# A change to a kernel

A Trainium2 kernel in raw Bass. Each change is traced through the code before it is run; then its result is given, and at the end why.

## The inputs

The reference program's inputs, by name, type and shape:

~~~text
L0_attn_x: float32 [16, 256, 128]
L0_attn_W_in: float32 [128, 512]
L0_attn_conv_w: float32 [4, 1, 256]
L0_attn_conv_b: float32 [256]
L0_attn_W_x: float32 [256, 96]
L0_attn_W_dt: float32 [64, 256]
L0_attn_b_dt: float32 [256]
L0_attn_A_log: float32 [256, 16]
L0_attn_D: float32 [256]
L0_attn_W_out: float32 [256, 128]
L0_ffn_gate_w: float32 [128, 64]
L0_ffn_gate_b: float32 [64]
L0_ffn_w1: float32 [64, 128, 512]
L0_ffn_b1: float32 [64, 512]
L0_ffn_w2: float32 [64, 512, 128]
L0_ffn_b2: float32 [64, 128]
~~~

## The kernel

This version passes the check below. Parts that the changes do not touch are left out, as marked.

~~~python
import concourse.bass as bass
from concourse import mybir
from contextlib import ExitStack
FP = mybir.dt.float32
BF = mybir.dt.bfloat16
I32 = mybir.dt.int32
U32 = mybir.dt.uint32
ALU = mybir.AluOpType
ACT = mybir.ActivationFunctionType
P = 128
T = 4096
D = 128
NI = T // P
E = 64
CAP = 64
H = 512
HC = H // P
# ... lines 18 to 21 left out
BS, SEQ = 16, 256
C2 = 2
NS = 16
DTR = 64
KC = 4
CH = 512
NQ = T // CH
# ... lines 29 to 32 left out
NCG = C2 * P // CW
# ... lines 34 to 58 left out
                  zeroed=16 * K, x_psum=PAIRS, xt=PAIRS, h_psum=PAIRS, hs=PAIRS, ht_psum=PAIRS, hb=PAIRS,
                  hT=PAIRS, y_psum=PAIRS, yo=PAIRS, gdiag=K * NI // 4 * 3, sum=8, x=8, x4=K * 8)
def macaron(nc, x_in, W_in, conv_w, conv_b, W_x, W_dt, b_dt, A_log, D_w, W_out,
            gate_w, gate_b, w1, b1, w2, b2, out):
    ctx = ExitStack()
    with ctx:
        def sb(name, shape, dt=FP):
            return ctx.enter_context(nc.sbuf_tensor(name, shape, dt))
        xn_dram = [nc.dram_tensor(f"xn_dram{f}", [T, D], FP).ap() for f in range(2)]
        y_dram = [nc.dram_tensor(f"y_dram{f}", [K * T, D], FP).ap() for f in range(2)]
        c_dram = nc.dram_tensor("c_dram", [NQ, NS, CH], FP).ap()
        dt_dram = nc.dram_tensor("dt_dram", [NQ, C2 * P, CH], FP).ap()
        b2_dram = nc.dram_tensor("b2_dram", [3, E, D], BF).ap()
        X = sb("X", [P, NI, D])
        R1 = sb("R1", [P, 4096])
        R2 = sb("R2", [P, 4096])
        BIG = sb("BIG", [P, 32768])
        ident = sb("ident", [P, P])
        zeros = sb("zeros", [P, 128])
        gw = sb("gw", [P, E])
# ... lines 79 to 85 stand in the diff
        Wdt = sb("Wdt", [DTR + 1, C2 * P])
        Wout = sb("Wout", [P, C2, D])
        An4 = sb("An4", [P, NCG, GS])
        fold64 = sb("fold64", [P, 64])
        fold32 = sb("fold32", [P, CW])
        state_more = sb("state_more", [P, 2, C2 * CH])
        stack = sb("stack", [P, T], BF)
        st = sb("st", [P, NI, 6])
        mv = sb("mv", [P, NI, 2])
        rstd = sb("rstd", [P, NI])
        nmr = sb("nmr", [P, NI])
        gate = sb("gate", [P, NI, K])
        gsum = sb("gsum", [P, NI])
        low = sb("low", [P, K, NI], BF)
        high = sb("high", [P, 1])
        earlier = sb("earlier", [P, P], BF)
        ones = sb("ones", [P, P], BF)
        one = sb("one", [1, P])
        ixb = sb("ixb", [P, K, NI], BF)
        ci = sb("ci", [P, PAIRS], I32)
        si = sb("si", [P, PAIRS], I32)
        gtmp = sb("gtmp", [P, 1])
        tok_idx = sb("tok_idx", [P, PAIRS], I32)
        row_idx = sb("row_idx", [P, PAIRS], I32)
# ... lines 110 to 113 left out
        ix8 = small[:, 896:1152].bitcast(U32).rearrange("p (i k) -> p i k", k=8)
        b2_rows = small[0:E, 1440:1440 + D]
        b2_parts = small[0:E, 1568:1568 + 3 * D // 2].bitcast(BF).rearrange("e (w d) -> e w d", w=3)
        b2_rest = small[0:E, 1760:1760 + D]
        code_sb = small[:, 1152:1152 + CAP]
        rf = small[:, 1280:1280 + 5 * PAIRS].rearrange("p (m j) -> p m j", m=5)
        XN = R1[:, :].rearrange("p (i d) -> p i d", d=D)
        XT = R2[:, :]
        wbuf = [BIG[:, 2048 * s:2048 * s + 2048] for s in range(RING)]
        wbuf += [R1[:, 2048:4096], state_more[:, :, :].rearrange("p u n -> p (u n)")]
        w1s = [w[:, 0:1024].rearrange("p (a h) -> p a h", a=2) for w in wbuf]
        w2s = [w[:, 1024:2048].rearrange("p (a c d) -> p a c d", a=2, c=HC) for w in wbuf]
        B0 = 2048 * RING
        V = R2[:, 0:3072].bitcast(BF).rearrange("p (k e i) -> p k e i", k=K, i=NI)
        mask = R2[:, 3072:3328].bitcast(BF).rearrange("p (e q) -> p e q", q=NQ)
        running = R2[:, 3328:3840].rearrange("p (e q) -> p e q", q=NQ)
        marks = BIG[:, B0:B0 + 1024].bitcast(BF).rearrange("p (e i) -> p e i", i=NI)
        prefix = BIG[:, B0 + 1024:B0 + 2048].bitcast(BF).rearrange("p (e i) -> p e i", i=NI)
        W = BIG[:, B0 + 2048:B0 + 8192].bitcast(BF)\
# ... lines 133 to 139 stand in the diff
        hb = [BIG[:, B1 + 1024 + 512 * u:B1 + 1536 + 512 * u] for u in range(2)]
        hT = [BIG[:, B1 + 2048 + 512 * u:B1 + 2560 + 512 * u].rearrange("p (c n) -> p c n", c=HC)
              for u in range(2)]
        xt = [BIG[:, B1 + 3072 + 128 * u:B1 + 3200 + 128 * u] for u in range(2)]
        yo = [BIG[:, B1 + 3328 + 128 * s:B1 + 3456 + 128 * s] for s in range(RING)]
        b2s = [BIG[0:3, B1 + 4352 + 128 * s:B1 + 4480 + 128 * s].bitcast(BF).rearrange("w (a d) -> w a d", a=2)
               for s in range(RING)]
        B2 = B1 + 4352 + 128 * RING
        iotaE = BIG[:, B2:B2 + 1024].bitcast(BF).rearrange("p (e i) -> p e i", i=NI)
        place = [BIG[:, c:c + 1024].bitcast(BF).rearrange("p (n i) -> p n i", i=NI)
                 for c in (B0, B0 + 1024, B1 + 3072)]
        assert B2 + 1024 <= 32768
        xg = [R1[:, 128 * s:128 * s + 128] for s in range(RING)]
        gdiag = [R2[:, :], BIG[:, B0:B0 + 4096], BIG[:, B0 + 4096:B0 + 8192]]
        YK = BIG[:, 0:K * 4096].rearrange("p (k i d) -> p k i d", k=K, d=D)
        dA = BIG[:, 0:6144].rearrange("p (u b g t) -> p u b g t", u=6, b=2, g=2)
        state = [BIG[:, 6144 + 1024 * u:7168 + 1024 * u] for u in range(3)]
        prod = [BIG[:, 9216 + 1024 * u:10240 + 1024 * u].rearrange("p (b g t) -> p b g t", b=2, g=2) for u in range(RP)]
        dB = [BIG[:, 16384 + 4096 * u:20480 + 4096 * u].rearrange("p (k n s) -> p k n s", k=4, n=NS) for u in range(2)]
        HH = [BIG[:, 24576 + 1024 * u:25600 + 1024 * u].rearrange("p (h t) -> p h t", h=C2) for u in range(2)]
        SG = [BIG[:, 26624 + 1024 * u:27648 + 1024 * u].rearrange("p (h t) -> p h t", h=C2) for u in range(3)]
        dtR = [w.rearrange("p (b t) -> p b t", b=2) for w in
               [BIG[:, 29696 + 512 * u:30208 + 512 * u] for u in range(6)] + [R1[:, 512 * u:512 * u + 512] for u in range(2)]]
        XTp = [R1[:, 1024 + 520 * u:1024 + 520 * u + 2 * 259].rearrange("p (b t) -> p b t", b=2) for u in range(2)]
# ... lines 164 to 167 left out
        DT, DTU = [state_more[:, u, :].rearrange("p (h t) -> p h t", h=C2) for u in range(2)]
        dT = [small[:, 1024 * u:1024 * u + 1024].rearrange("p (k c) -> p k c", k=4) for u in range(2)]
        ps = ctx.enter_context(nc.psum_tensor("ps", [P, 8, 512], FP))
        L = ps[:, 0:4, :].rearrange("p g (k e) -> p (g k) e", e=E)
        G = Sems(ctx, nc, "g")
        M = Sems(ctx, nc, "m")
# ... lines 174 to 180 left out
        def ln_vector(e, S, before_stats=None):
# ... lines 182 to 197 left out
            step(nc.vector.tensor_scalar(v, mv[:, :, 1], EPS, None, ALU.add))
            step(nc.vector.tensor_single_scalar(z.bitcast(I32), v.bitcast(I32), 1, ALU.arith_shift_right))
            step(nc.vector.tensor_scalar(rstd[:, :].bitcast(I32), z.bitcast(I32), -1.0, float(0x5F3759DF),
                                         ALU.mult, ALU.add))
            for k in range(3):
                step(nc.vector.tensor_tensor(y, rstd[:, :], rstd[:, :], ALU.mult))
                step(nc.vector.scalar_tensor_tensor(out=z, in0=y, scalar=-0.5, in1=v, op0=ALU.mult, op1=ALU.mult))
                step(nc.vector.scalar_tensor_tensor(out=rstd[:, :], in0=z, scalar=1.5, in1=rstd[:, :],
                                                    op0=ALU.add, op1=ALU.mult))
            step(nc.vector.scalar_tensor_tensor(out=nmr[:, :], in0=mv[:, :, 0], scalar=-1.0, in1=rstd[:, :],
                                                op0=ALU.mult, op1=ALU.mult))
        def ln_normalise(e, S):
            for i in range(NI):
                if i % 4 < 3:
                    nc.vector.tensor_scalar(XN[:, i, :], X[:, i, :], mv[:, i, 0:1], rstd[:, i:i + 1],
                                            ALU.subtract, ALU.mult).then_inc(S("normed"), 1)
        def ln_scalar(e, S, ST):
            e.wait_ge(*ST.at("rstd", STAT_TOTALS["rstd"]))
            for i in range(3, NI, 4):
                nc.scalar.activation(XN[:, i, :], X[:, i, :], ACT.Identity, bias=nmr[:, i:i + 1],
                                     scale=rstd[:, i:i + 1]).then_inc(S("normed_act"), 1)
# ... lines 219 to 226 left out
        def ln_copy(e, S, g):
            e.wait_ge(*S.at("transposed", g + 1))
            src = ps[:, 4 + g % 4, :].rearrange("d (k p) -> d k p", k=4)
            dst = XT.rearrange("d (i p) -> d i p", i=NI)[:, 4 * g:4 * g + 4, :]
# ... lines 231 to 238 left out
        def moe_sync(e, S, f):
# ... lines 240 to 272 left out
            if f == 0:
                for k in range(K):
                    e.dma_start(y_dram[0][k * T:(k + 1) * T, :].rearrange("(p i) d -> p i d", p=P),
                                zeros[:, :].unsqueeze(1).broadcast_to([P, 32, 128])).then_inc(S("zeroed"), 16)
# ... lines 277 to 286 left out
        def moe_scalar(e, S, LS, f):
# ... lines 288 to 292 left out
            for k in range(K):
                e.wait_ge(*S.at("V", k + 1))
                nc.scalar.activation(W[:, k, 0], V[:, k], ACT.Copy, scale=high[:, 0:1]).then_inc(S("WH"), 1)
# ... lines 296 to 308 left out
            def gate_diagonals(j, s, r):
                if s % 4 == 3:
                    return
                for k in range(K):
                    nc.scalar.activation(gdiag[k][:, bass.ds(P * j, P)], ident[:, :], ACT.Copy,
                                         scale=gate[:, bass.ds(j, 1), k]).then_inc(S("gdiag"), 1)
# ... lines 315 to 332 left out
        def moe_tensor(e, S, LS, f):
            def logits(g):
                e.wait_ge(*LS.at("xT", 2 * g + 2))
                for k in range(8):
                    i = 8 * g + k
                    last = nc.tensor.matmul(ps[:, g, E * k:E * k + E], XT[:, i * P:i * P + P], gw[:, :],
# ... lines 339 to 342 left out
            else:
                e.wait_ge(M("x"), NQ)
            for g in range(4):
                nc.tensor.matmul(ps[:, g, :], one[:, :], gb[:, :].unsqueeze(1).broadcast_to([1, 8, E]),
# ... lines 347 to 437 left out
        def moe_vector(e, S, LS, f, before_stats=None):
# ... lines 439 to 449 left out
            nc.vector.tensor_tensor(gate[:, :, :], m8[:, :, 0:K], m8[:, :, 0:1].broadcast_to([P, NI, K]),
# ... lines 451 to 453 left out
            for k in range(K):
                nc.vector.tensor_tensor(V[:, k], iotaE, ixb[:, k, :].unsqueeze(1).broadcast_to([P, E, NI]),
                                        ALU.is_equal).then_inc(S("V"), 1)
            for k in range(1, K):
# ... lines 458 to 460 left out
                nc.vector.tensor_tensor(marks, V[:, 0] if k == 1 else marks, V[:, k], ALU.add)\
                    .then_inc(S("marks"), 1)
            nc.vector.tensor_tensor(W[:, 0, 1], V[:, 0], low[:, 0, :].unsqueeze(1).broadcast_to([P, E, NI]),
                                    ALU.mult).then_inc(S("WL"), 1)
            e.wait_ge(*S.at("before", 1))
            e.wait_ge(*S.at("mask", 2))
            nc.vector.tensor_tensor_scan(running.rearrange("p e q -> p (e q)"), mask.rearrange("p e q -> p (e q)"),
                                         ps[:, 7, :], 0.0, ALU.mult, ALU.add).then_inc(S("running"), 1)
# ... lines 469 to 471 left out
            nc.vector.tensor_tensor(prefix_j[:, 0], ps[:, 4, :].rearrange("p (e q) -> p e q", q=NQ), running,
                                    ALU.add).then_inc(S("prefix"), 1)
            for j in range(1, 4):
                e.wait_ge(*S.at("prefix", j))
                nc.vector.tensor_tensor(prefix_j[:, j], prefix_j[:, j - 1], marks_j[:, j - 1], ALU.add)\
                    .then_inc(S("prefix"), 1)
            e.wait_ge(*S.at("prefix", 4))
            nc.vector.tensor_tensor(picked, V, prefix.unsqueeze(1).broadcast_to([P, K, E, NI]), ALU.mult)\
                .then_inc(S("picked"), 1)
            half = E // 2
            for n in range(6):
                e.wait_ge(*S.at("picked", n + 1))
                nc.vector.tensor_tensor(picked[:, :, 0:half], picked[:, :, 0:half], picked[:, :, half:2 * half],
                                        ALU.add).then_inc(S("picked"), 1)
                half //= 2
            e.wait_ge(*S.at("picked", 7))
            for k in range(K):
                nc.vector.tensor_tensor(place[k], iotaE, picked[:, k, 0:1, :].broadcast_to([P, CAP, NI]),
# ... lines 490 to 495 left out
            nc.vector.scalar_tensor_tensor(out=gate[:, :, :], in0=gate[:, :, :], scalar=0.5,
                                           in1=gsum[:, :].unsqueeze(2).broadcast_to([P, NI, K]),
                                           op0=ALU.mult, op1=ALU.mult).then_inc(S("gs"), 1)
# ... lines 499 to 505 left out
            base, tok, k32, row, empty = [rf[:, m, :] for m in range(5)]
# ... lines 507 to 511 left out
            nc.vector.tensor_scalar(base, high_part, float(NI), float(-NI), ALU.mult, ALU.add).then_inc(S("decode"), 1)
            e.wait_ge(*S.at("decode", 3))
            nc.vector.tensor_tensor(tok, base, si[:, :], ALU.add).then_inc(S("decode"), 1)
# ... lines 515 to 517 left out
            nc.vector.tensor_scalar(empty, high_part, 0.0, float(2 * K * T), ALU.is_equal, ALU.mult)\
                .then_inc(S("decode"), 1)
            e.wait_ge(*S.at("decode", 5))
            nc.vector.scalar_tensor_tensor(out=row, in0=k32, scalar=float(T // NI), in1=tok,
                                           op0=ALU.mult, op1=ALU.add).then_inc(S("decode"), 1)
            e.wait_ge(*S.at("decode", 8))
            nc.vector.tensor_tensor(row_idx[:, :], row, empty, ALU.add).then_inc(S("decode"), 1)
# ... lines 525 to 531 left out
            def bias1(j, s, r):
# ... lines 533 to 535 left out
                bias = b1T[:, bass.ds(2 * HC * j, 2 * HC)].unsqueeze(2).broadcast_to([P, 2 * HC, CAP])
                nc.vector.tensor_tensor(hb[s % 2].rearrange("p (c n) -> p c n", n=CAP),
                                        ps[:, 3 + s % 2, :].rearrange("p (c n) -> p c n", n=CAP), bias,
                                        ALU.add).then_inc(S("hb"), 1)
# ... lines 540 to 548 left out
        def moe_residual(e, S, f, g):
            i = 4 * g + 3
            e.wait_ge(G(f"yk{PIECE[g]}"), 16 * K * (f + 1))
            for k in range(K):
                if k:
                    e.wait_ge(*S.at("x4", K * g + k))
                nc.vector.scalar_tensor_tensor(out=X[:, i, :], in0=YK[:, k, i, :], scalar=gate[:, i, k:k + 1],
                                               in1=X[:, i, :], op0=ALU.mult, op1=ALU.add).then_inc(S("x4"), 1)
                if k == 0:
                    e.wait_ge(*S.at("sum", g + 1))
                    t = X[:, 4 * g:4 * g + 3, :].rearrange("p i d -> p (i d)")
                    nc.vector.tensor_tensor(t, t, ps[:, g, 0:3 * D], ALU.add).then_inc(S("x"), 1)
# ... lines 561 to 568 left out
        def moe_pool(e, S, LS, f):
# ... lines 570 to 576 left out
            for k in range(1, K):
                e.wait_ge(*S.at("V", k + 1))
                nc.gpsimd.tensor_tensor(W[:, k, 1], V[:, k], low[:, k, :].unsqueeze(1).broadcast_to([P, E, NI]),
                                        ALU.mult).then_inc(S("WL_pool"), 1)
# ... lines 581 to 604 left out
        def wait(e, name, value):
            if value > 0:
                e.wait_ge(M(name), value)
        def place_of(n):
            return n // 8, n // 4 % 2, n % 4
        def mamba_sync(e):
            for b in range(NQ):
                wait(e, "bc", b + 1)
                e.dma_start(c_dram[b], bc[NS:2 * NS, :]).then_inc(M("c_stored"), 16)
                wait(e, "c_stored", 16 * (b + 1))
                wait(e, "prod", STEPS * (b - 1))
                e.dma_start(Cf[b % 2].rearrange("p g b t -> p (g b t)"),
                            c_dram[b].rearrange("(s g) t -> s (g t)", s=SLOTS).unsqueeze(1)
                            .broadcast_to([SLOTS, CW, GS * CH])).then_inc(M("c_loaded"), 16)
                for h in range(C2):
                    wait(e, "dt", 2 * b + h + 1)
                    e.dma_start(dt_dram[b, h * P:h * P + P, :], DT[:, h, :]).then_inc(M("dt_stored"), 16)
                wait(e, "dt_stored", 32 * (b + 1))
                for cg in range(NCG):
                    wait(e, "dA", STEPS * (b - 1) + 8 * (cg // 4) + 4 + cg % 4 + 1)
                    e.dma_start(dtR[cg].rearrange("p b t -> p (b t)"),
                                dt_dram[b, CW * cg:CW * cg + CW, :].unsqueeze(0)
                                .broadcast_to([SLOTS, CW, CH])).then_inc(M(f"dtr{cg // 4}"), 16)
        def mamba_tensor(e):
            def transposes(f):
                wait(e, "xn", f + 1)
                wait(e, "dtuT", 2 * f - 2)
# ... lines 632 to 651 stand in the diff
                nc.tensor.matmul(ps[:, 6 + h, :], Wg[:, h * P:h * P + P], XTp[b % 2][:, :, KC - 1:KC - 1 + SEQ],
                                 start=True, stop=True).then_inc(M("gate_psum"), 1)
            def x_proj(b):
                wait(e, "gate", 2 * b + 2)
                wait(e, "h", b + 1)
                for h in range(C2):
                    last = nc.tensor.matmul(ps[0:DTR + 2 * NS, 7, :], Wx[:, h, :], HH[b % 2][:, h, :],
                                            start=(h == 0), stop=(h == C2 - 1))
                last.then_inc(M("x_psum"), 1)
            def block_of(row, k):
                return row.rearrange("p (m k) -> p k m", k=4)[:, k]
            def b_transposes(b):
                wait(e, "bc", b + 1)
                wait(e, "y", 2 * b - 2)
                for k in range(4):
                    last = nc.tensor.transpose(ps[:, 5, NS * k:NS * k + NS], block_of(bc[0:NS, :], k),
                                               ident[DTR:DTR + NS, DTR:DTR + NS])
                last.then_inc(M("bt_psum"), 1)
            def dt_proj(b, h):
# ... lines 671 to 673 left out
            def dtu_transposes(b, m):
# ... lines 675 to 679 left out
                for k in range(2):
                    for h in range(C2):
                        last = nc.tensor.transpose(ps[:, 7, C2 * P * k + P * h:C2 * P * k + P * h + P],
                                                   block_of(DTU[:, h, :], 2 * m + k), ident[:, :])
                last.then_inc(M("dtuT_psum"), 1)
            def dbu(st):
                q, n = divmod(st, STEPS)
                h, gp, j = place_of(n)
                c0 = P * h + CW * j
                wait(e, "scanned", st - 1)
                if n == 0:
                    wait(e, "diag", 4 * q + 4)
                    wait(e, "dtuT", 2 * q + 2)
                for k in range(4):
                    for b in range(2):
                        for slot in range(SLOTS):
                            n0 = GS * slot + 2 * gp
                            last = nc.tensor.matmul(
                                ps[CW * slot:CW * slot + CW, 2 * (st % 2) + b, :]
                                .rearrange("p (g s k) -> p k g s", g=2, k=4)[:, k],
                                dT[q % 2][64 * b:64 * b + 64, k, c0:c0 + CW],
                                dB[q % 2][64 * b:64 * b + 64, k, n0:n0 + 2, :], start=True, stop=True)
# ... lines 702 to 708 stand in the diff
                    wait(e, "y", 2 * q)
                wait(e, "h", q + 1)
                nc.tensor.matmul(ps[:, 4 + h, :], diagD[:, h, :], HH[q % 2][:, h, :], start=True, stop=False)\
                    .then_inc(M("skip"), 1)
            def sum_states(q, h, gp, g):
                st = STEPS * q + 8 * h + 4 * gp
                wait(e, "prod", st + 4)
                for j in range(SLOTS):
                    last = nc.tensor.matmul(ps[CW * j:CW * j + CW, 4 + h, :], fold32[:, :], prod[(st + j) % RP][:, :, g, :],
                                            start=False, stop=(gp == 1 and g == 1))
                if g == 1:
                    last.then_inc(M("summed"), 1)
            def out_proj(q, j0, j1):
                if j0 == 0:
                    wait(e, "y", 2 * q + 2)
                    wait(e, "dt", min(2 * NQ, 2 * q + 5))
                    wait(e, "dtuT", min(2 * NQ, 2 * q + 4))
                    wait(e, "x", q)
                for j in range(j0, j1):
                    for h in range(C2):
                        last = nc.tensor.matmul(ps[:, 7, P * j:P * j + P],
                                                SG[q % 3][:, h, :].rearrange("p (t j) -> p j t", j=4)[:, j],
                                                Wout[:, h, :], start=(h == 0), stop=(h == C2 - 1))
# ... lines 732 to 737 stand in the diff
                run, prev, back, front = 0 <= q < NQ, q >= 1, 0 <= b < NQ, f < NQ
                for n in range(STEPS):
                    if 0 <= STEPS * q + n + 2 < STEPS * NQ:
                        dbu(STEPS * q + n + 2)
                    if n == 0:
                        if prev:
                            sum_states(q - 1, 1, 1, 0)
                        if front:
                            transposes(f)
                    if n == 1:
                        if prev:
                            sum_states(q - 1, 1, 1, 1)
                        if back:
                            gates(b, 0)
                    if n == 2 and back:
                        gates(b, 1)
                    if n == 3 and run:
                        skip(q, 0)
                    if n == 4 and run:
                        sum_states(q, 0, 0, 0)
                    if n == 5:
                        if run:
                            sum_states(q, 0, 0, 1)
                        if back:
                            x_proj(b)
                    if n == 6 and back:
                        b_transposes(b)
                    if n == 7 and back:
                        dt_proj(b, 0)
                        dt_proj(b, 1)
                    if n == 8 and run:
                        sum_states(q, 0, 1, 0)
                    if n == 9:
                        if run:
                            sum_states(q, 0, 1, 1)
                        if prev:
                            out_proj(q - 1, 0, 2)
                    if n == 10:
# ... lines 776 to 805 stand in the diff
                for j in range(4):
                    i = 4 * q + j
                    last = nc.scalar.activation(XNc[:, j, :], X[:, i, :], ACT.Identity, bias=nmr[:, i:i + 1],
                                                scale=rstd[:, i:i + 1])
                last.then_inc(M("xn"), 1)
            def xt_copy(f):
                wait(e, "t_psum", f + 1)
                wait(e, "gate_psum", 2 * f - 2)
                for bb in range(2):
                    last = nc.scalar.activation(XTp[f % 2][:, bb, KC - 1:].rearrange("d (p j) -> d j p", j=4),
                                                ps[:, 7, :].rearrange("d (j b p) -> d b j p", j=4, b=2)[:, bb],
                                                ACT.Copy)
                last.then_inc(M("XT"), 1)
# ... lines 819 to 833 stand in the diff
                    nc.scalar.activation(SG[q % 3], SG[q % 3], ACT.Silu).then_inc(M("sg"), 1)
                nc.scalar.preload_act_table_set("natural_log_exp_and_others")
            def x_parts(b):
                wait(e, "x_psum", b + 1)
                wait(e, "dt_psum", 2 * b)
                nc.scalar.activation(ts[0:DTR, :], ps[0:DTR, 7, :], ACT.Copy)
                wait(e, "bt_psum", b)
                wait(e, "c_stored", 16 * b)
                nc.scalar.activation(bc, ps[DTR:DTR + 2 * NS, 7, :], ACT.Copy).then_inc(M("bc"), 1)
            def softplus_rest(b, h):
                m = 2 * b + h + 1
                wait(e, "dt_psum", m)
                wait(e, "dtuT_psum", 2 * b)
                z = DTU[:, h, :]
                nc.scalar.activation(z, ps[:, 7 - h, :], ACT.Abs).then_inc(M("soft"), 1)
                wait(e, "soft", 3 * m - 2)
                nc.scalar.activation(z, z, ACT.Exp, scale=-1.0).then_inc(M("soft"), 1)
                wait(e, "soft", 3 * m - 1)
                nc.scalar.activation(z, z, ACT.Ln, bias=1.0).then_inc(M("soft"), 1)
            def dtu_copy(b, m):
                wait(e, "dtuT_psum", 2 * b + m + 1)
                nc.scalar.activation(dT[b % 2][:, 2 * m:2 * m + 2], ps[:, 7, :].rearrange("p (k c) -> p k c", k=2),
                                     ACT.Copy).then_inc(M("dtuT"), 1)
            def decays(st):
                q, n = divmod(st, STEPS)
                h, gp, j = place_of(n)
                cg = SLOTS * h + j
                if gp == 0 and j == 0:
                    e.wait_ge(M(f"dtr{h}"), 64 * (q + 1))
                wait(e, "scanned", st - 5)
                for g in range(2):
                    last = nc.scalar.activation(dA[:, st % 6, :, g, 1:SEQ], dtR[cg][:, :, 1:SEQ], ACT.Exp,
                                                scale=An4[:, cg, 2 * gp + g:2 * gp + g + 1])
                last.then_inc(M("dA"), 1)
            e.wait_ge(*LST[1].at("rstd", STAT_TOTALS["rstd"]))
            e.wait_ge(M("pads"), 4)
            normalise(0)
            for q in range(-2, NQ):
                b, f = q + 1, q + 2
                run, back, front = 0 <= q < NQ, 0 <= b < NQ, f < NQ
# ... lines 874 to 881 stand in the diff
                        if run or back:
                            silus(q, b, run, back)
                    if n == 3 and back:
                        gate_copy(b, 0)
                        gate_copy(b, 1)
                    if n == 6 and back:
                        x_parts(b)
                    if n == 8 and back:
                        softplus_rest(b, 0)
                    if n == 9 and back:
                        softplus_rest(b, 1)
                    if n == 10 and q + 3 < NQ:
                        normalise(q + 3)
                    if n == 12 and back:
# ... lines 896 to 903 stand in the diff
                nc.vector.memset(XTp[u][:, :, 0:KC - 1], 0.0).then_inc(M("pads"), 1)
            nc.vector.memset(ts[DTR:DTR + 1, :], 1.0).then_inc(M("pads"), 1)
            nc.vector.memset(dA[:, :, :, :, 0:1].rearrange("p u b g t -> p (u b g) t"), 0.0).then_inc(M("pads"), 1)
            def diagonal(b, k):
                wait(e, "bt_psum", b + 1)
# ... lines 909 to 914 stand in the diff
                nc.vector.scalar_tensor_tensor(out=DT[:, h, :], in0=ps[:, 7 - h, :], scalar=0.0, in1=DTU[:, h, :],
                                               op0=ALU.max, op1=ALU.add).then_inc(M("dt"), 1)
            def y_out(q, h):
                wait(e, "summed", 4 * q + 2 * h + 2)
                wait(e, "sg", q + 1)
                nc.vector.tensor_tensor(SG[q % 3][:, h, :], ps[:, 4 + h, :], SG[q % 3][:, h, :], ALU.mult)\
                    .then_inc(M("y"), 1)
            def scan(st):
                wait(e, "dA", st + 1)
                wait(e, "dbu", st + 1)
                wait(e, "prod", st - 2)
                u = 2 * (st % 2)
                nc.vector.tensor_tensor_scan(state[st % 3], dA[:, st % 6].rearrange("p b g t -> p (b g t)"),
# ... lines 928 to 934 stand in the diff
                    if run:
                        scan(STEPS * q + n)
                    if n == 2 and prev:
                        y_out(q - 1, 1)
                    if 7 <= n <= 10 and back:
                        diagonal(b, n - 7)
                    if n == 8 and back:
                        dt(b, 0)
                    if n == 10 and back:
                        dt(b, 1)
                    if n == 11:
                        if run:
# ... lines 947 to 952 stand in the diff
            nc.vector.tensor_tensor(t, t, ps[:, 7, :], ALU.add).then_inc(M("x"), 1)
        def mamba_residual_ahead(e, i):
            if i == NI - 4:
                mamba_residual(e, NQ - 1)
            if i % 4 == 0:
                e.wait_ge(M("x"), i // 4 + 1)
        def mamba_pool(e):
            def times_c(st):
                q, n = divmod(st, STEPS)
                gp = place_of(n)[1]
                wait(e, "scanned", st + 1)
                if n == 0:
                    wait(e, "c_loaded", 16 * (q + 1))
                if st >= RP:
                    wait(e, "summed", (st - RP) // 4 + 1)
                nc.gpsimd.tensor_tensor(prod[st % RP], state[st % 3].rearrange("p (b g t) -> p b g t", b=2, g=2),
                                        Cf[q % 2][:, 2 * gp:2 * gp + 2].rearrange("p g b t -> p b g t"), ALU.mult)\
                    .then_inc(M("prod"), 1)
            def dtu(b, h):
                wait(e, "dt", 2 * b + h + 1)
                wait(e, "h", b + 1)
                nc.gpsimd.tensor_tensor(DTU[:, h, :], DT[:, h, :], HH[b % 2][:, h, :], ALU.mult)\
                    .then_inc(M("dtu"), 1)
            for q in range(-1, NQ):
                for n in range(STEPS):
                    if q >= 0:
                        times_c(STEPS * q + n)
                    if q + 1 < NQ and n == 9:
                        dtu(q + 1, 0)
                    if q + 1 < NQ and n == 11:
                        dtu(q + 1, 1)
        block = ctx.enter_context(nc.Block())
        @block.sync
        def _(e):
            xv = x_in.rearrange("(q b) (r j) d -> q (b r) (j d)", b=2, j=4)
            for q in range(NQ):
                e.dma_start(X[:, 4 * q:4 * q + 4, :].rearrange("p j d -> p (j d)"), xv[q]).then_inc(G(f"x{q // 2}"), 16)
            e.dma_start(gw[:, :], gate_w).then_inc(G("gwb"), 16)
            e.dma_start(gb[:, :], gate_b.rearrange("(a n) -> a n", a=1)).then_inc(G("gwb"), 16)
            e.dma_start(rows, b1).then_inc(G("rows"), 16)
            e.dma_start(b2_rows, b2).then_inc(G("b2"), 16)
# ... lines 994 to 1004 stand in the diff
            e.dma_start(Wout[:, :, :], W_out.rearrange("(h p) n -> p h n", p=P)).then_inc(G("mw"), 16)
            e.wait_ge(G("zero"), 3)
            moe_sync(e, F[0], 0)
            for k in range(K):
                e.dma_start(y_dram[1][k * T:(k + 1) * T, :].rearrange("(p i) d -> p i d", p=P),
                            zeros[:, :].unsqueeze(1).broadcast_to([P, 32, 128])).then_inc(M("zeroed"), 16)
            mamba_sync(e)
            e.wait_ge(M("o_psum"), NQ)
            moe_sync(e, F[1], 1)
            for i0, i1 in OUT_PIECES:
                e.wait_ge(*F[1].at("x", i1 // 4))
                e.wait_ge(*F[1].at("x4", K * i1 // 4))
                ov = out.rearrange("(q b) (r j) d -> q (b r) (j d)", b=2, j=4)
                for q in range(i0 // 4, i1 // 4):
                    e.dma_start(ov[q], X[:, 4 * q:4 * q + 4, :].rearrange("p j d -> p (j d)")).then_inc(G("out"), 16)
            e.wait_ge(G("out"), 16 * NQ)
        @block.gpsimd
        def _(e):
            def expert_numbers():
                nc.gpsimd.iota(iotaE, pattern=[[1, E], [0, NI]], base=0, channel_multiplier=0,
                               allow_small_or_imprecise_dtypes=True).then_inc(G("code"), 1)
            nc.gpsimd.memset(vrow, 0.0).then_inc(G("zero"), 1)
# ... lines 1027 to 1035 left out
                           allow_small_or_imprecise_dtypes=True).then_inc(G("code"), 1)
            nc.gpsimd.memset(earlier[:, :], -1.0).then_inc(G("ones"), 1)
            nc.gpsimd.memset(ones[:, :], 1.0).then_inc(G("ones"), 1)
            nc.gpsimd.memset(one[:, :], 1.0).then_inc(G("ones"), 1)
            e.wait_ge(G("ones"), 3)
            nc.gpsimd.affine_select(out=earlier[:, :], in_=earlier[:, :], compare_op=ALU.is_gt, fill=0.0, base=1,
                                    pattern=[[-1, P]], channel_multiplier=1).then_inc(G("code"), 1)
            e.wait_ge(G("ident"), 1)
            nc.gpsimd.tensor_tensor(fold64[:, :], ident[:, 0:64], ident[:, 64:128], ALU.add).then_inc(G("fold"), 1)
            e.wait_ge(G("fold"), 1)
            nc.gpsimd.tensor_tensor(fold32[:, :], fold64[:, 0:CW], fold64[:, CW:2 * CW], ALU.add)\
                .then_inc(G("fold"), 1)
            e.wait_ge(G("b2"), 16)
            nc.gpsimd.tensor_copy(b2_parts[:, 0, :], b2_rows).then_inc(G("b2_split"), 1)
            e.wait_ge(G("b2_split"), 1)
            nc.gpsimd.tensor_tensor(b2_rest, b2_rows, b2_parts[:, 0, :], ALU.subtract).then_inc(G("b2_split"), 1)
            e.wait_ge(G("b2_split"), 2)
            nc.gpsimd.tensor_copy(b2_parts[:, 1, :], b2_rest).then_inc(G("b2_split"), 1)
            e.wait_ge(G("b2_split"), 3)
            nc.gpsimd.tensor_tensor(b2_parts[:, 2, :], b2_rest, b2_parts[:, 1, :], ALU.subtract)\
# ... lines 1056 to 1064 stand in the diff
            expert_numbers()
            moe_pool(e, F[1], LNS[1], 1)
            for s in range(RING):
                e.wait_ge(G(f"scattered{s}"), 2 * 16 * ROUNDS)
        @block.scalar
        def _(e):
            for c in range(HC):
                e.wait_ge(G("biasT"), c + 1)
                nc.scalar.activation(b1T[:, :].rearrange("p (j c a) -> p c a j", a=2, c=HC)[:, c],
                                     ps[:, 4 + c, 0:E].rearrange("p (a j) -> p a j", a=2), ACT.Copy)\
                    .then_inc(G("bias"), 1)
            for h in range(C2):
                e.wait_ge(G("vT"), h + 1)
                nc.scalar.activation(vcol[:, h, :], ps[:, 2 + h, 0:8], ACT.Copy).then_inc(G("vcol"), 1)
            e.wait_ge(G("An4"), 1)
            nc.scalar.activation(An4[:, :, :], ps[:, 1, 0:NCG * GS].rearrange("p (n g) -> p n g", g=GS), ACT.Exp)\
                .then_inc(G("A"), 1)
            e.wait_ge(G("A"), 1)
            nc.scalar.activation(An4[:, :, :], An4[:, :, :], ACT.Copy, scale=-1.0).then_inc(G("A"), 1)
            for h in range(C2):
                e.wait_ge(G("vcol"), h + 1)
                nc.scalar.activation(diagD[:, h, :], ident[:, :], ACT.Copy, scale=vcol[:, h, 1:2])\
                    .then_inc(M("diagD"), 1)
            moe_scalar(e, F[0], LNS[0], 0)
            e.wait_ge(G("A"), 2)
            mamba_scalar(e)
            moe_scalar(e, F[1], LNS[1], 1)
        @block.vector
        def _(e):
            moe_vector(e, F[0], LNS[0], 0, lambda i: e.wait_ge(G(f"x{i // 8}"), 32) if i % 8 == 0 else None)
            mamba_vector(e)
            moe_vector(e, F[1], LNS[1], 1, lambda i: mamba_residual_ahead(e, i))
            for g in range(8):
                moe_residual(e, F[1], 1, g)
        @block.tensor
        def _(e):
            e.wait_ge(G("ident"), 1)
            e.wait_ge(G("rows"), 16)
# ... lines 1103 to 1109 stand in the diff
            for h in range(C2):
                for j in range(SLOTS):
                    for slot in range(SLOTS):
                        cg = SLOTS * h + j
                        last = nc.tensor.matmul(ps[CW * slot:CW * slot + CW, 1, GS * cg:GS * cg + GS],
                                                ident[:, CW * j:CW * j + CW], An[:, h, GS * slot:GS * slot + GS],
                                                start=True, stop=True)
            last.then_inc(G("An4"), 1)
            e.wait_ge(G("vcol"), C2)
            e.wait_ge(G("A"), 1)
            e.wait_ge(G("bias"), HC)
            e.wait_ge(G("gwb"), 32)
            moe_tensor(e, F[0], LNS[0], 0)
            mamba_tensor(e)
            moe_tensor(e, F[1], LNS[1], 1)
_INS = ['L0_attn_x', 'L0_attn_W_in', 'L0_attn_conv_w', 'L0_attn_conv_b', 'L0_attn_W_x', 'L0_attn_W_dt',
        'L0_attn_b_dt', 'L0_attn_A_log', 'L0_attn_D', 'L0_attn_W_out', 'L0_ffn_gate_w', 'L0_ffn_gate_b',
        'L0_ffn_w1', 'L0_ffn_b1', 'L0_ffn_w2', 'L0_ffn_b2']
_OUTS = [((BS, SEQ, D), 'float32')]
def kernel(**inputs):
# ... lines 1130 to 1144 left out
~~~

## The check

Each version is built for the chip and then run in the instruction-level simulator with its race detector on. The run must end, and the outputs must be finite and agree with the reference within bounds. A version can fail by a data race, a semaphore race, a deadlock, NaN or inf, wrong values, a read of memory that it has not written, or a refusal by the build. The simulator fills memory that was never written with NaN and refuses most reads of bytes that still belong to an earlier tile.

## Change 1, to the kernel above

~~~diff
--- before.py
+++ after.py
@@ -79,7 +79,7 @@
         gb = sb("gb", [1, E])
         b1T = sb("b1T", [P, PAIRS * HC * 2])
         Wg = sb("Wg", [P, C2 * P])
-        Wk = sb("Wk", [P, KC, C2 * P])
+        Wr = sb("Wr", [P, C2 * P])
         vcol = sb("vcol", [P, C2, 8])
         Wx = sb("Wx", [P, C2, DTR + 2 * NS])
         diagD = sb("diagD", [P, C2, P])
@@ -133,7 +133,6 @@
             .rearrange("p (k w e i) -> p k w e i", k=K, w=2, i=NI)
         B1 = B0 + 8192
         vrow = BIG[0:8, B1:B1 + C2 * P]
-        Wraw = BIG[:, B1 + 256:B1 + 256 + C2 * P]
         An = BIG[:, B1 + 512:B1 + 512 + C2 * NS].rearrange("p (h n) -> p h n", h=C2)
         picked = BIG[:, B1:B1 + 3072].bitcast(BF).rearrange("p (k e i) -> p k e i", k=K, i=NI)
         hs = [BIG[:, B1 + 512 * u:B1 + 512 * u + 512] for u in range(2)]
@@ -632,20 +631,17 @@
                 for j in range(4):
                     last = nc.tensor.transpose(ps[:, 7, j * P:j * P + P], XNc[:, j, :], ident[:, :])
                 last.then_inc(M("t_psum"), 1)
-            def raw(f, h, k0, k1):
-                if k0 == 0 and h == 0:
-                    wait(e, "XT", f + 1)
+            def raw(f, h):
+                wait(e, "XT", f + 1)
+                if h == 0:
                     wait(e, "dt", 2 * f)
-                if k0 == 0 and h == 1:
+                else:
                     wait(e, "y", 2 * f - 3)
-                for k in range(k0, k1):
-                    last = nc.tensor.matmul(ps[:, 6 - 2 * h, :], Wk[:, k, h * P:h * P + P], XTp[f % 2][:, :, k:k + SEQ],
-                                            start=(k == 0), stop=(k == KC - 1))
-                if k1 == KC:
-                    last.then_inc(M("raw_psum"), 1)
+                nc.tensor.matmul(ps[:, 6 - 2 * h, :], Wr[:, h * P:h * P + P], XTp[f % 2][:, :, KC - 1:KC - 1 + SEQ],
+                                 start=True, stop=True).then_inc(M("raw_psum"), 1)
             def gates(b, h):
                 if h == 0:
-                    wait(e, "raw", 2 * b + 1)
+                    wait(e, "tap", 6 * b + 5)
                 else:
                     wait(e, "XT", min(NQ, b + 2))
                     wait(e, "dtuT", 2 * b)
@@ -702,7 +698,7 @@
                 last.then_inc(M("dbu"), 1)
             def skip(q, h):
                 if h == 0:
-                    wait(e, "raw", min(2 * NQ, 2 * q + 4))
+                    wait(e, "tap", min(6 * NQ, 6 * q + 12))
                     wait(e, "y", 2 * q - 1)
                 else:
                     wait(e, "diag", min(4 * NQ, 4 * q + 8))
@@ -732,6 +728,7 @@
                 if j1 == 4:
                     last.then_inc(M("o_psum"), 1)
             e.wait_ge(M("pads"), 4)
+            e.wait_ge(G("mw"), 16 * 6)
             e.wait_ge(M("diagD"), C2)
             for q in range(-2, NQ + 1):
                 b, f = q + 1, q + 2
@@ -776,30 +773,22 @@
                         if prev:
                             out_proj(q - 1, 2, 4)
                         if front:
-                            raw(f, 0, 0, 1)
+                            raw(f, 0)
                     if n == 11:
                         if run:
                             skip(q, 1)
-                        if front:
-                            raw(f, 0, 1, 2)
                     if n == 12:
                         if run:
                             sum_states(q, 1, 0, 0)
                         if back:
                             dtu_transposes(b, 0)
-                        if front:
-                            raw(f, 0, 2, 3)
                     if n == 13:
                         if run:
                             sum_states(q, 1, 0, 1)
                         if back:
                             dtu_transposes(b, 1)
                         if front:
-                            raw(f, 0, 3, 4)
-                    if n == 14 and front:
-                        raw(f, 1, 0, 2)
-                    if n == 15 and front:
-                        raw(f, 1, 2, 4)
+                            raw(f, 1)
         def mamba_scalar(e):
             def normalise(q):
                 wait(e, "t_psum", q)
@@ -819,15 +808,15 @@
             def raw_copy(f, h):
                 wait(e, "raw_psum", 2 * f + h + 1)
                 wait(e, "skip", 2 * f - 2)
-                nc.scalar.activation(HH[f % 2][:, h, :], ps[:, 6 - 2 * h, :], ACT.Identity, bias=vcol[:, h, 0:1])\
-                    .then_inc(M("raw"), 1)
+                nc.scalar.activation(HH[f % 2][:, h, :], ps[:, 6 - 2 * h, :], ACT.Identity, bias=vcol[:, h, 0:1],
+                                     scale=vcol[:, h, 1 + KC:2 + KC]).then_inc(M("raw"), 1)
             def gate_copy(b, h):
                 wait(e, "gate_psum", 2 * b + h + 1)
                 wait(e, "o_psum", b - 2)
                 nc.scalar.activation(SG[b % 3][:, h, :], ps[:, 6 + h, :], ACT.Copy).then_inc(M("gate"), 1)
             def silus(q, b, run, back):
                 if back:
-                    wait(e, "raw", 2 * b + 2)
+                    wait(e, "tap", 6 * b + 6)
                     nc.scalar.activation(HH[b % 2], HH[b % 2], ACT.Silu).then_inc(M("h"), 1)
                 if run:
                     wait(e, "gate", 2 * q + 2)
@@ -874,8 +863,6 @@
                 for n in range(STEPS):
                     if 0 <= STEPS * q + n + 4 < STEPS * NQ:
                         decays(STEPS * q + n + 4)
-                    if n == 0 and back:
-                        raw_copy(b, 1)
                     if n == 1:
                         if front:
                             xt_copy(f)
@@ -896,8 +883,10 @@
                         dtu_copy(b, 0)
                     if n == 13 and back:
                         dtu_copy(b, 1)
+                    if n == 11 and front:
+                        raw_copy(f, 0)
                     if n == 14 and front:
-                        raw_copy(f, 0)
+                        raw_copy(f, 1)
         def mamba_vector(e):
             ln_vector(e, LST[1], lambda i: moe_residual_ahead(e, F[0], i))
             for u in range(2):
@@ -909,6 +898,16 @@
                 nc.vector.tensor_tensor(dB[b % 2][:, k], fold64[:, :].unsqueeze(1).broadcast_to([P, NS, 64]),
                                         ps[:, 5, NS * k:NS * k + NS].unsqueeze(2).broadcast_to([P, NS, 64]), ALU.mult)\
                     .then_inc(M("diag"), 1)
+            def tap(f, k):
+                back = KC - 1 - k
+                for h in range(C2):
+                    wait(e, "raw", 2 * f + h + 1)
+                    if k:
+                        wait(e, "tap", 6 * f + 2 * (k - 1) + h + 1)
+                    o = HH[f % 2][:, h, :].rearrange("p (b t) -> p b t", b=2)[:, :, back:]
+                    row = ps[:, 6 - 2 * h, :].rearrange("p (b t) -> p b t", b=2)[:, :, 0:SEQ - back]
+                    nc.vector.scalar_tensor_tensor(out=o, in0=row, scalar=vcol[:, h, 2 + k:3 + k], in1=o,
+                                                   op0=ALU.mult, op1=ALU.add).then_inc(M("tap"), 1)
             def dt(b, h):
                 wait(e, "soft", 3 * (2 * b + h + 1))
                 wait(e, "dt_stored", 32 * b)
@@ -928,7 +927,7 @@
                                              ps[:, u:u + 2, :].rearrange("p b n -> p (b n)"), 0.0, ALU.mult, ALU.add)\
                     .then_inc(M("scanned"), 1)
             wait(e, "pads", 4)
-            for q in range(-1, NQ + 1):
+            for q in range(-2, NQ + 1):
                 b = q + 1
                 run, prev, back = 0 <= q < NQ, q >= 1, 0 <= b < NQ
                 for n in range(STEPS):
@@ -947,6 +946,9 @@
                             y_out(q, 0)
                         if prev and run:
                             mamba_residual(e, q - 1)
+                    if n == 15 and q + 2 < NQ:
+                        for k in range(KC - 1):
+                            tap(q + 2, k)
         def mamba_residual(e, q):
             e.wait_ge(M("o_psum"), q + 1)
             t = X[:, 4 * q:4 * q + 4, :].rearrange("p i d -> p (i d)")
@@ -994,11 +996,10 @@
             e.wait_ge(G("zero"), 1)
             for k, v in enumerate((conv_b, D_w)):
                 e.dma_start(vrow[k:k + 1, :], v.rearrange("(a c) -> a c", a=1)).then_inc(G("vr"), 16)
+            e.dma_start(vrow[2:2 + KC, :], conv_w.rearrange("k o c -> k (o c)")).then_inc(G("vr"), 16)
             e.dma_start(An[:, :, :], A_log.rearrange("(h p) n -> p h n", p=P)).then_inc(G("vr"), 16)
-            e.dma_start(Wraw, W_in[:, 0:C2 * P]).then_inc(G("mw"), 16)
+            e.dma_start(Wr[:, :], W_in[:, 0:C2 * P]).then_inc(G("mw"), 16)
             e.dma_start(Wg[:, :], W_in[:, C2 * P:2 * C2 * P]).then_inc(G("mw"), 16)
-            e.dma_start(Wk[:, :, :].rearrange("p k c -> p (k c)"),
-                        conv_w.rearrange("k o c -> o (k c)").broadcast_to([P, KC * C2 * P])).then_inc(G("mw"), 16)
             e.dma_start(Wx[:, :, :], W_x.rearrange("(h p) n -> p h n", p=P)).then_inc(G("mw"), 16)
             e.dma_start(Wdt[0:DTR, :], W_dt).then_inc(G("mw"), 16)
             e.dma_start(Wdt[DTR:DTR + 1, :], b_dt.rearrange("(a c) -> a c", a=1)).then_inc(G("mw"), 16)
@@ -1056,9 +1057,6 @@
                 .then_inc(G("b2_split"), 1)
             e.wait_ge(G("b2_split"), 4)
             e.dma_start(b2_dram.rearrange("w e d -> e w d"), b2_parts).then_inc(G("b2_stored"), 16)
-            e.wait_ge(G("mw"), 16 * 7)
-            nc.gpsimd.tensor_tensor(Wk[:, :, :], Wk[:, :, :], Wraw.unsqueeze(1).broadcast_to([P, KC, C2 * P]),
-                                    ALU.mult).then_inc(G("Wk"), 1)
             moe_pool(e, F[0], LNS[0], 0)
             mamba_pool(e)
             e.wait_ge(M("o_psum"), NQ)
@@ -1103,7 +1101,7 @@
             for c in range(HC):
                 nc.tensor.transpose(ps[:, 4 + c, 0:E], rows.rearrange("e (p c) -> e c p", c=HC)[:, c, :],
                                     ident[0:E, 0:E]).then_inc(G("biasT"), 1)
-            e.wait_ge(G("vr"), 16 * 3)
+            e.wait_ge(G("vr"), 16 * 4)
             for h in range(C2):
                 nc.tensor.transpose(ps[:, 2 + h, 0:8], vrow[:, h * P:(h + 1) * P], ident[0:8, 0:8])\
                     .then_inc(G("vT"), 1)
~~~

### Trace

1. The hunks, in order.
- `Wk` [P, 4, 256] becomes `Wr` [P, 256]. `Wraw` in BIG goes.
- `raw(f, h)` is one matmul per half, into bank 6 (h=0) or bank 4 (h=1).
- `gates` and `skip` wait on M `tap` instead of `raw`.
- The tensor queue waits for G `mw` 96. Its raw calls move to n=10 and n=13.
- `raw_copy` gains a scale from `vcol` column 5. `silus` waits on `tap`. `raw_copy(f,0)` is at n=11 and `raw_copy(f,1)` at n=14; the call at n=0 goes.
- `tap` is new on the vector queue at n=15, and that loop now starts at q=-2.
- `conv_w` goes into `vrow[2:6]`, counted on `vr`. The `mw` loads change. The pool product and G `Wk` go, and the `vr` wait rises to 64.

2. Is the convolution the same function? Before, tap k multiplied `XTp[..., k:k+SEQ]`, whose element t is x[t+k-3], by W_in times conv_w[k]. Scaling an output channel commutes with the matmul. Now the row r[t] is formed with slice 3:259. `raw_copy` gives w3·r[t]+bias, and `tap(f,k)` adds w_k·r[t-(3-k)] for t ≥ 3-k within each 256-long sequence. For k=0, back=3: output columns 3..255 take row columns 0..252, 253 each. For k=2, back=1: 255 each. The omitted head columns met zero pads before. The rearrangement `"p (b t)"` with b=2 keeps the sequences apart. The functions agree.

3. Are the `vcol` columns right? `vrow` row 0 is `conv_b`, row 1 is `D_w`, rows 2..5 are the four filters. `1 + KC` is column 5, filter 3. `2 + k` for k=0..2 is columns 2..4. The transpose and copy already carry eight columns. `vrow[2:2+KC]` is [4, 256], equal to `"k o c -> k (o c)"` with o=1, as the old broadcast of one o row implies. The DMA follows `e.wait_ge(G("zero"), 1)`, so the pool memset of `vrow` is finished. `vr` receives conv_b, D_w, conv_w and An: 64, and the tensor queue waits `16 * 4` before transposing.

4. Are the weight loads covered? `mw` receives Wr, Wg, Wx, Wdt, the Wdt bias row and Wout: six, 96. Seven minus Wraw and Wk plus Wr gives the same. The tensor queue's `e.wait_ge(G("mw"), 16 * 6)` precedes every mamba matmul, and the pool's wait of 112 is removed, so nobody printed waits beyond 96. No printed line waits on G `Wk`; a hidden one cannot be judged. `Wr` is its own allocation and smaller than `Wk`. The sync queue issues all six before `moe_sync`, so the wait cannot be circular.

5. Bank 6, raw(f,0) at n=10 of q=f-2. The earlier user is `dt(b,1)`, with b=q+1, reading `ps[:, 7 - h, :]`. `wait(e, "dt", 2 * f)` is 2q+4 = 2b+2, exactly after `dt(b,1)`; that in turn follows the Abs read through `soft`. Who next writes bank 6? `gates(f,0)` in the following trip, with `tap` 6b+5, b=f. Per f the tap increments are (k0,h0), (k0,h1), (k1,h0), (k1,h1), (k2,h0), (k2,h1). The fifth is the last read of bank 6, so 6f+5 is exact. The values are 5 for f=0, 29 for f=4 and 47 for f=7.

6. Bank 4, raw(f,1) at n=13. The previous reader is `y_out(q,0)`, the (2q+1)th `y`, and 2f-3 = 2q+1. For q=-2 and -1 the value is negative and nothing has accumulated there. The next writer is `skip(q',0)`, q'=q+1, waiting `tap` min(48, 6q'+12). The bank holds f=q'+1, whose sixth tap is number 6(q'+2)=6q'+12. q'=0 gives 12; q'=3 gives 30; q'=7 gives 48 by the cap, and all eight blocks have then finished. Could bank 4 or 6 be written in between by another tensor call? n=11 `skip(q,1)` uses bank 5, n=12 and 13 `sum_states(q,1,...)` bank 5, `dtu_transposes` bank 7, `dbu` banks 0..3. None does.

7. Can scalar and vector meet in one bank? The skill page on PSUM says two engines on one bank and quadrant collide even if both read. `tap` h=0 waits `raw` 2f+1, after the scalar read of bank 6. While `raw_copy(f,1)` reads bank 4, the tap reads bank 6. `tap` h=1 waits 2f+2. `raw` rises only from the scalar queue, in the order (f,0), (f,1). Disjoint banks close this.

8. Same-engine chain in `tap`. The VectorE page says its drain does not make a read-after-write safe. For k≥1 the wait is 6f+2(k-1)+h+1: k=1,h=0 waits 6f+1; k=1,h=1 waits 6f+2; k=2,h=0 waits 6f+3; k=2,h=1 waits 6f+4. Each is the previous increment of that half. k=0 reads what `raw_copy` wrote, covered by `raw`.

9. HH[f%2], shared with block f-2. Readers are x_proj, `dtu` and skip of f-2. `wait(e, "skip", 2 * f - 2)` is reached after `skip(q,1)`, later in the tensor queue than x_proj. Pool `dtu(f-2,·)` ran at q=f-3; that trip's dtu transposes used its output, and the scalar `dtu_copy` waited on those through `dtuT_psum`. Whether `dtu_transposes` waits on `dtu` stands in left-out lines; the old `raw_copy(f,0)`, at n=14 of the same trip, had the same `skip` wait. `silus(b)` waits `tap` 6b+6, all six, before Silu in place; its `h` feeds x_proj, skip and dtu. Next `raw_copy` of that parity is later on the scalar queue.

10. Deadlock from the earlier copy? Scalar n=11 needs raw_psum from tensor n=10 and skip(q,1) from tensor n=11. Tensor n=10 needs `dt(b,1)`, vector n=10, needing softplus at scalar n=9. skip(q,1) needs `diag` 4q+8, vector n=10, and y 2q, vector n=2. The dbu at tensor n=11 is 16q+13 and needs `scanned` 16q+12, vector n=11, whose dA was issued at scalar n=7. Sync's last dtR load needs dA up to 16q+16, issued at scalar n=11 before `raw_copy`. Nothing reaches past scalar n=11.

11. Vector n=15 waits `raw` 2f+2, scalar n=14, from tensor n=13, from `y` 2q+1, vector n=11. Tensor n=14's dbu(16q+16) needs scanned 16q+15, vector n=14, and `dtuT` 2q+4, scalar n=13. No cycle. At q=-2 the vector queue does only taps for f=0, fed by raw_copy at n=11 and 14. At q=5 it does f=7; at q=6 `q + 2 < NQ` is false. The count ends at 48. At q=-1, scalar n=1 `silus` for b=0 waits tap 6, available from q=-2.

12. Operand rules. `scalar_tensor_tensor` takes one PSUM tensor, one SBUF tensor and a [P,1] scalar, output fp32 SBUF starting at partition 0; the VectorE limit of one PSUM input is kept. `activation` with AP scale and bias is within the ScalarE affine. The matmul is 512 columns, one bank. `vcol` reaches the vector queue through the `vcol` waits and then `raw`.

13. Weighing: counts, banks and reuse all close. The riskiest new access is the late bank 4 and 6 read by `tap`, closed by `wait(e, "tap", 6 * b + 5)` and `wait(e, "tap", min(6 * NQ, 6 * q + 12))`. What remains open is only hidden waits on removed names. The forecast is a pass.

Verdict before the run: it passes the check (chance of passing: 88 in 100).

### Result

The version passed the check. It also gave the right result on a Trainium2 chip.

## Why change 1 passed

A near version failed with a semaphore race:

~~~text
SemaphoreRace: The program ends on core 0 but no engine of the core is ordered after these semaphore increments. Wait for each on core 0 before the program ends (a plain Pool drain also waits for Pool's own DMAs):
  semaphore $109 g_mw: SP (I-73) (incremented it to 80), SP (I-74) (incremented it to 96)
~~~

From that version to this one:

~~~diff
--- before.py
+++ after.py
@@ -729,4 +729,5 @@
                     last.then_inc(M("o_psum"), 1)
             e.wait_ge(M("pads"), 4)
+            e.wait_ge(G("mw"), 16 * 6)
             e.wait_ge(M("diagD"), C2)
             for q in range(-2, NQ + 1):
~~~

The change holds. The place where the near version shows that it could break is the completion of the weight loads.

In the passing kernel the Pool queue ran `e.wait_ge(G("mw"), 16 * 7)` before forming `Wk`. The change deletes that wait together with the product. Six loads remain on `mw`: Wr, Wg, Wx, Wdt, the bias row and Wout, 6 × 16 = 96. The new `e.wait_ge(G("mw"), 16 * 6)` on the tensor queue takes over the full count, ahead of every mamba matmul.

The near version lacks only that line. The message says that no engine is ordered after SP (I-73), which brought `g_mw` to 80, and SP (I-74), which brought it to 96. These are likely the bias row and Wout loads, by issue order. The rule comes from the message: for each DMA increment like these, some engine of the core must be ordered after it before the program ends. Why only the last two are named is not printed.

The line also orders the loaded data before its use. The skill page on DMA says that only the full increment shows that data has landed. The message names no data race.

The taps hold by their own counts: 6b+5 frees bank 6, and min(48, 6q+12) frees bank 4.

The trace in hindsight. Step 4 decided it. It counted 96, saw the wait of 112 go, and placed the new tensor wait before the matmuls. It treated that wait as cover for data and did not state the rule about increments left unordered at program end, which is what the near version broke.

Step 6 is false at the start of the pipeline. For f=0 the next writer of bank 4 is raw(1,1) at q=-1, not a skip, and the previous reader there is the last h=1 tap of block 0, not `y_out`. The `y` wait does not cover that reuse. It holds because x_proj(0), earlier on the tensor queue, waits for `h` 1, and `silus` gives that only after `tap` 6. Recounted: bank 6 is free at 5, 29 and 47 taps for f=0, 4 and 7; `skip(q,0)` waits for 12, 30 and 48 taps for q=0, 3 and 7 before it writes bank 4.

Step 9 leaned on left-out lines of `dtu_transposes`, and step 4 left hidden waits on removed names open. The pass settles both for the checker. The chip run gave the right result, which shows the function holds there.

To carry over. When a change deletes a computation and with it the only full wait on a DMA semaphore, recount the remaining loads and check that some engine still waits for the whole total before the data is used and before the program ends.
